# A change to a kernel

A Trainium2 kernel in raw Bass. Each change is traced through the code before it is run; then its result is given, and at the end why.

## The inputs

The reference program's inputs, by name, type and shape:

~~~text
L0_attn_x: float32 [2, 1024, 512]
L0_attn_wq: float32 [512, 512]
L0_attn_wk: float32 [512, 512]
L0_attn_wv: float32 [512, 512]
L0_attn_wo: float32 [512, 512]
L0_ffn_W_base: float32 [512, 512]
L0_ffn_b_base: float32 [512]
L0_ffn_W_router: float32 [8, 512]
L0_ffn_A_stack: float32 [8, 16, 512]
L0_ffn_B_stack: float32 [8, 512, 16]
~~~

## The kernel

This version passes the check below. Parts that the changes do not touch are left out, as marked.

~~~python
from contextlib import ExitStack
import numpy as np
import concourse.bass as bass
from concourse import mybir
F32 = mybir.dt.float32
F32R = mybir.dt.float32r
BF16 = mybir.dt.bfloat16
U32 = mybir.dt.uint32
ACT = mybir.ActivationFunctionType
ALU = mybir.AluOpType
AX = mybir.AxisListType
P = 128
B, S, D = 2, 1024, 512
H, HD = 32, 16
E, R = 8, 16
ER = E * R
KT = D // P
CHUNK = 512
CHUNKS = S // CHUNK
TPC = CHUNK // P
NCH = B * CHUNKS
QH = 4
NG = H // QH
ROUNDS = B * NG
GW = QH * HD
TT = S // P
PARTS = 3
SLOTS = 6
KROWS = SLOTS * HD
MROWS = KROWS + 2
THETA = 10000.0
EPS = 1e-5
SCALE = float(HD) ** -0.5
LORA_SCALE = 32.0 / R
MASKED = -1e30
RING = 3
FLIGHT = 2
PC = 4
TILES = B * TT
WEIGHT_TURNS = KT + 3
STAGED = 16 * (5 + KT)
def max_tasks():
    tasks = []
    for i in [*range(TPC, TT), *range(TPC)]:
        width = (i + 1) * P
        for part, w in enumerate([min(width, CHUNK)] + ([width - CHUNK] if width > CHUNK else [])):
            per = min(QH, CHUNK // w)
            per = 1 if per == 3 else per
            for h in range(0, QH, per):
                tasks.append((i, part, h, per, w))
    return tasks
def preln_block(nc, x, wq, wk, wv, wo, w_base, b_base, w_router, a_stack, b_stack, cos_t, sin_t, consts, out):
    tasks = max_tasks()
    NT = len(tasks)
    units = [(1, j) for j in range(TT)] + [(0, j) for j in range(TPC)]
    NU = len(units)
# ... lines 57 to 61 left out
    LATE = sum(t[0] >= TPC for t in tasks)
    extras, turn_of, given = {}, {}, 0
    for k, piece in enumerate(pieces_of_work):
        upto = NT * sum(spans[:k + 1]) // sum(spans)
        here = []
        for f in range(given, upto):
            here.append(f)
            if f == LATE + 2:
                here.append("M1")
        if piece == (TT + 1, 2):
            here.append("O0")
        given = upto
        extras[piece] = here
    extras["end"] = ["M0", "O1"]
    order = [e for here in extras.values() for e in here]
    turn_of = {e: k for k, e in enumerate(e for e in order if e not in ("O0", "O1"))}
    TURNS = len(turn_of)
    FIRST_TURNS = NT + 2
    BANKS = 3
    assert given == NT and RING % BANKS == 0
    with ExitStack() as ctx:
        def sb(name, shape, dt=F32):
            return ctx.enter_context(nc.sbuf_tensor(name, shape, dt))
        def sem(name):
            return ctx.enter_context(nc.semaphore(name))
# ... lines 87 to 94 left out
        bt_hl = sb("bt_hl", [P, 2, D], F32R)
        bias = sb("bias", [P, D])
        small = sb("small", [P, 280])
        mxp = sb("mxp", [P, QH, TPC, 2])
        nm = sb("nm", [P, CHUNKS, QH, TPC])
        mrow = sb("mrow", [P, CHUNKS, 2, P], BF16)
        rc = sb("rc", [P, CHUNKS, CHUNK // (2 * HD), 1])
        ident = cst[:, 0:P]
        iota = cst[:, 3 * P:3 * P + E]
        KB = 256
        def slicer(tensor):
            return lambda at, n: tensor[:, int(at * KB):int((at + n) * KB)]
        with ExitStack() as stage:
            def own(name, shape, dt=F32):
                return stage.enter_context(nc.sbuf_tensor(name, shape, dt))
# ... lines 110 to 122 left out
        att = sb("att", [P, B * KT, S])
        with ExitStack() as stage:
            region = slicer(stage.enter_context(nc.sbuf_tensor("arena2", [P, 92 * KB], F32)))
        qs = region(0, 24).bitcast(BF16).rearrange("p (s c h n) -> p s c h n", s=RING, c=CHUNKS, h=QH)
        ks = region(24, 24).bitcast(BF16).rearrange("p (s h n) -> p s h n", s=RING, h=QH)
        pr = region(48, 24).rearrange("p (s h n) -> p s h n", s=RING, h=QH)
        vs = region(72, 12).rearrange("p (s j h d) -> p s j h d", s=RING, j=TT, h=QH)
        ot, dn = (region(84 + 4 * k, 4).rearrange("p (c n) -> p c n", c=2) for k in range(2))
        with ExitStack() as stage:
            stage.enter_context(nc.sbuf_tensor("last_slot", [P, 8 * KB], F32))
            at_hl = stage.enter_context(nc.sbuf_tensor("at_hl", [P, FLIGHT, 2, KT, P], F32R))
            xnT_hl = stage.enter_context(nc.sbuf_tensor("xnT_hl", [P, FLIGHT, 2, KT, P], F32R))
            hT_hl = stage.enter_context(nc.sbuf_tensor("hT_hl", [P, FLIGHT, 2, P], F32R))
            region = slicer(stage.enter_context(nc.sbuf_tensor("arena3", [P, 17 * KB], F32)))
        x1, x1b, xn, y3 = (region(4 * k, 4).rearrange("p (u n) -> p u n", u=FLIGHT) for k in range(4))
        h3 = region(16, 1).rearrange("p (u n) -> p u n", u=FLIGHT)
        xr = v_all[:].rearrange("p j (b d) -> p j b d", b=B)
        xrf = v_all[:].rearrange("p j n -> p (j n)")
        ps = ctx.enter_context(nc.psum_tensor("ps", [P, 8, 512], F32))
        pieces = nc.dram_tensor("pieces", [2, PARTS, ROUNDS, QH, HD, S], BF16).ap()
        stats = small[:, 0:24].rearrange("p (t n) -> p t n", t=4)
        mv = small[:, 24:32].rearrange("p (t n) -> p t n", t=4)
        veps = small[:, 32:36]
        rstd = small[:, 36:40]
        mhalf = small[:, 40:44]
        top = small[:, 48:80].rearrange("p (u n) -> p u n", u=4)
# ... lines 149 to 169 left out
        m1_ready, rc_ready = sem("m1_ready"), sem("rc_ready")
# ... lines 171 to 178 left out
        ones_set, vs_ready = sem("ones_set"), sem("vs_ready")
        stack_loaded = [sem(f"stack_loaded{s}") for s in range(RING)]
        rows_loaded = [sem(f"rows_loaded{c}") for c in range(CHUNKS)]
        bank_filled, bank_emptied = sem("bank_filled"), sem("bank_emptied")
        late_reduced, nm_ready = sem("late_reduced"), sem("nm_ready")
        k_scores, exp_done, pv_done = sem("k_scores"), sem("exp_done"), sem("pv_done")
        o_copied, dn_ready, scaled, divided = sem("o_copied"), sem("dn_ready"), sem("scaled"), sem("divided")
        att_stored = [sem(f"att_stored{c}") for c in range(CHUNKS)]
        xr_loaded, tiles_there = sem("xr_loaded"), sem("tiles_there")
        ath_ready, atl_ready, wo_ready = sem("ath_ready"), sem("atl_ready"), sem("wo_ready")
        x1_ready, aggr3, eps3, rstd3, xn3 = (sem(n) for n in ("x1_ready", "aggr3", "eps3", "rstd3", "xn3"))
        xnT_ready, xnh_ready, xnl_ready, ar_ready = (sem(n) for n in ("xnT_ready", "xnh_ready", "xnl_ready", "ar_ready"))
        x1b_ready, gap_ready, ex_ready, h_ready = (sem(n) for n in ("x1b_ready", "gap_ready", "ex_ready", "h_ready"))
        hT_ready, hh_ready, hl_ready = sem("hT_ready"), sem("hh_ready"), sem("hl_ready")
        y_psum, y_read = sem("y_psum"), sem("y_read")
        y_stored = [sem(f"y_stored{u}") for u in range(FLIGHT)]
        TP, QK, VP = (0, 1), (2, 3, 4, 5), (6, 7)
        KS_BANK, RING_BANK, O_BANK = 0, 4, 7
        BASE, WO_BANK, XT_BANK, HT_BANK, AR_BANK = 0, 2, 4, 5, 6
        MAXIMA_DONE = BANKS + FIRST_TURNS + (ROUNDS - 1) * TURNS
        PV_DONE = RING + ROUNDS * NU
        ATT_ROUND = 16 * QH
        def turn(n, e):
            if isinstance(n, int) and n == -1:
                return e if e in range(NT) else NT + ("M1", "M0").index(e)
            return n * TURNS + (FIRST_TURNS + turn_of[e])
        def ring_bank(n, s, e):
            if isinstance(n, int):
                return RING_BANK + turn(n, e) % BANKS
            return RING_BANK + (FIRST_TURNS + s * TURNS + turn_of[e]) % BANKS
        def all_steps(eng, step):
            for t in range(FLIGHT):
                step(t, t)
            with eng.Fori(0, (TILES - 2 * FLIGHT) // FLIGHT) as i:
                for u in range(FLIGHT):
                    step(i * FLIGHT + FLIGHT + u, u)
            for t in range(TILES - FLIGHT, TILES + 2):
                step(t, t % FLIGHT)
        def has(t, ahead):
            return not isinstance(t, int) or 0 <= t + ahead < TILES
        def att_tile(t, u):
            return att[:, u * KT:(u + 1) * KT, bass.ds((t - u) * (P // B), P)]
        def weight_turn(g):
            bank = ps[:, TP[g % 2]]
            if g < KT:
                return wb_hl[:, :, g], bank
            if g == KT:
                return ar_hl[:, :, :, 0:ER], bank.rearrange("p (k n) -> p k n", k=KT)
            if g == KT + 1:
                return ar_hl[:, :, :, ER:ER + E], bank[:, 0:KT * E].rearrange("p (k n) -> p k n", k=KT)
            return bt_hl[:], bank
        def alone(eng):
            eng.sem_inc(carried, 1)
        block = ctx.enter_context(nc.Block())
        xrows = x.rearrange("b (c t p) d -> (b c) p t d", c=CHUNKS, p=P)
        @block.sync
        def _(sp):
            for done in (*stored, *y_stored):
                sp.sem_inc(done, 16)
            for done in att_stored:
                sp.sem_inc(done, ATT_ROUND)
            sp.dma_start(cst[:], consts).then_inc(consts_loaded, 16)
            sp.dma_start(xin, xrows[0]).then_inc(x_loaded, 16)
            for w, src in enumerate((wq, wk, wv)):
                sp.dma_start(w_raw[:, w], src.rearrange("(k p) n -> p k n", p=P)).then_inc(weights_loaded[w], 16)
                if w == 0:
                    sp.dma_start(cs[:, 0], cos_t).then_inc(tables_loaded, 16)
                    sp.dma_start(cs[:, 1], sin_t).then_inc(tables_loaded, 16)
            for k in range(NCH):
                b, c = k // CHUNKS, k % CHUNKS
                for m in range(2 * KT):
# ... lines 250 to 252 left out
                    row = b * NG * GW + (m % KT) * P
                    sp.dma_start(dst[row:row + P, :, c * CHUNK:(c + 1) * CHUNK], pc[:, t % PC]).then_inc(stored[t % PC], 16)
                    if m == 0 and k + 1 < NCH:
                        sp.wait_ge(tp_ready, TPC * (k + 1))
# ... lines 257 to 266 left out
            sp.wait_ge(v_copied, 2 + TPC * NCH)
            def load_round(n, s):
                for qk, dst, use in ((0, qs, (0, 0, 0, 1, 1, 2)), (1, ks, (0, 1, 2, 0, 1, 0))):
                    for slot, part in enumerate(use):
                        src = pieces[qk, part].rearrange("n h d t -> d n h t")[:, bass.ds(n, 1)].rearrange("d n h t -> d (n h) t")
                        if qk == 0:
                            src = src.rearrange("d h (c t) -> d c h t", c=CHUNKS)
                        sp.dma_start(dst[HD * slot:HD * (slot + 1), s], src).then_inc(stack_loaded[s], 16)
            def load_rows(n, s, c):
                sp.wait_ge(bank_emptied, BANKS + turn(n - 1, ("M0", "M1")[c]) + 1)
                for a in range(2):
                    sp.dma_start(qs[KROWS + a:KROWS + a + 1, s, c].rearrange("p h (i t) -> p (h i) t", t=P),
                                 mrow[0:QH * TPC, c, a, :]).then_inc(rows_loaded[c], 16)
            def pack_outputs(n, pair, half, cc):
                sp.wait_ge(divided, 2 * n + cc + 1)
                for h in range(QH):
                    row = half * GW + h * HD
                    dst = att[row:row + HD, bass.ds(pair, 1), cc * CHUNK:(cc + 1) * CHUNK].rearrange("p o n -> p (o n)")
                    sp.dma_start(dst, ot[2 * HD * h:2 * HD * h + HD, cc]).then_inc(att_stored[cc], 16)
            def sp_round(n, u, pair):
                load_rows(n + 1, (u + 1) % RING, 1)
                pack_outputs(n, pair, u % 2, 0)
                load_rows(n + 1, (u + 1) % RING, 0)
                pack_outputs(n, pair, u % 2, 1)
                sp.wait_ge(pv_done, RING + NU * (n + 1))
            for n in range(RING):
                load_round(n, n)
            for c in (1, 0):
                load_rows(0, 0, c)
            PERIOD = 2 * RING
            LOOPED = (ROUNDS - 1 - RING) // PERIOD * PERIOD
            with sp.Fori(0, LOOPED // PERIOD) as i:
                for u in range(PERIOD):
                    n = i * PERIOD + u
                    sp_round(n, u, i * RING + u // 2)
                    load_round(n + RING, u % RING)
            for n in range(LOOPED, ROUNDS - 1):
                sp_round(n, n % PERIOD, n // 2)
                if n + RING < ROUNDS:
                    load_round(n + RING, n % RING)
                if n == ROUNDS - RING:
                    sp.wait_ge(vs_ready, ROUNDS)
                    for b in range(B):
                        for c in range(CHUNKS):
                            rows = x[b, (1 - c) * CHUNK:(2 - c) * CHUNK].rearrange("(j p) d -> p j d", p=P)
                            sp.dma_start(xr[:, c * TPC:(c + 1) * TPC, b], rows).then_inc(xr_loaded, 16)
            for cc in range(CHUNKS):
                pack_outputs(ROUNDS - 1, (ROUNDS - 1) // 2, (ROUNDS - 1) % 2, cc)
                sp.wait_ge(att_stored[cc], ATT_ROUND * (ROUNDS + 1))
                sp.sem_inc(tiles_there, B * TPC)
            for cc in range(CHUNKS):
                with sp.Fori(0, TPC) as i:
                    for b in range(B):
                        sp.wait_ge(y_read, FLIGHT + cc * B * TPC + i * B + b + 1)
                        dst = out[b, (1 - cc) * CHUNK:(2 - cc) * CHUNK].rearrange("(j p) d -> p j d", p=P)[:, bass.ds(i, 1)]
                        sp.dma_start(dst.rearrange("p j d -> p (j d)"), y3[:, b]).then_inc(y_stored[b], 16)
            for done in y_stored:
                sp.wait_ge(done, 16 + 16 * TT)
        @block.gpsimd
        def _(pool):
            nc.gpsimd.memset(mhalf, -0.5).then_inc(half_ready, 1)
            pool.sem_inc(p3_ready, 2)
            pool.wait_ge(half_ready, 1)
            for w in (1, 2):
                pool.wait_ge(wh_ready, w + 1)
                nc.gpsimd.tensor_tensor(w_hl[:, 1, w], w_raw[:, w], w_hl[:, 0, w].bitcast(F32), ALU.subtract).then_inc(
                    wl_ready_pool, 1)
            pool.wait_ge(tables_loaded, 32)
            with pool.Fori(0, B) as b:
                for c in range(CHUNKS):
                    k = b * CHUNKS + c
                    pool.wait_ge(aggr_done, k + 1)
                    alone(pool)
                    nc.gpsimd.tensor_scalar(veps, mv[:, :, 1], EPS, 1.0, ALU.add, ALU.mult).then_inc(eps_added, 1)
                    pool.wait_ge(eps_added, k + 1)
                    nc.gpsimd.tensor_tensor(rstd, veps, mhalf, ALU.pow).then_inc(rstd_ready, 1)
                    for m in range(2 * KT + 2):
                        t = k * 2 * KT + m
                        if m < 2 * KT:
                            pool.wait_ge(qf_ready, t + 1)
                            pool.wait_ge(r1_ready, t + 1)
                            nc.gpsimd.tensor_tensor(ro[:, m % 2], qf[:, m % 2], cs[:, 0, c * CHUNK:(c + 1) * CHUNK],
                                                    ALU.mult).then_inc(t1_ready, 1)
                        if m >= 2:
                            pool.wait_ge(p2_ready, t - 1)
                            v = (m - 2) % PC
                            nc.gpsimd.tensor_tensor(pc[:, v, 2], r1[:, m % 2], pc[:, v, 1], ALU.subtract).then_inc(p3_ready, 1)
            pool.wait_ge(v_copied, 2 + TPC * NCH)
            pool.wait_ge(wt_copied, WEIGHT_TURNS + 1)
            for s in range(PC):
                pool.wait_ge(stored[s], 16 * (1 + NCH * 2 * KT // PC))
            nc.gpsimd.memset(ks[KROWS:MROWS], 1.0).then_inc(ones_set, 1)
            pool.wait_ge(ones_set, 1)
            nc.gpsimd.memset(vs[:, :, :, :, HD:2 * HD], 1.0).then_inc(ones_set, 1)
            def gather_v(n, s):
                src = v_all[:, :, bass.ds(n * GW, GW)].rearrange("p j (h d) -> p j h d", h=QH)
                nc.gpsimd.tensor_copy(vs[:, s, :, :, 0:HD], src).then_inc(vs_ready, 1)
            for n in range(RING):
                gather_v(n, n)
            with pool.Fori(0, (ROUNDS - 1) // RING - 1) as i:
                for u in range(RING):
                    n = i * RING + u
                    pool.wait_ge(pv_done, RING + NU * (n + 1))
                    gather_v(n + RING, u)
            for n in range(ROUNDS - 1 - RING, ROUNDS - 1):
                if n + RING < ROUNDS:
                    pool.wait_ge(pv_done, RING + NU * (n + 1))
                    gather_v(n + RING, n % RING)
            def low_att(t, u):
                pool.wait_ge(ath_ready, t + 1)
                nc.gpsimd.tensor_tensor(at_hl[:, u, 1], att_tile(t, u), at_hl[:, u, 0].bitcast(F32), ALU.subtract).then_inc(
                    atl_ready, 1)
            def pool_step(t, u):
                if has(t, 1):
                    low_att(t + 1, (u + 1) % FLIGHT)
                if has(t, 0):
                    pool.wait_ge(aggr3, t + 1)
                    alone(pool)
                    nc.gpsimd.tensor_scalar(veps[:, u:u + 1], mv[:, u, 1:2], EPS, 1.0, ALU.add, ALU.mult).then_inc(eps3, 1)
                    pool.wait_ge(eps3, t + 1)
                    nc.gpsimd.tensor_tensor(rstd[:, u:u + 1], veps[:, u:u + 1], mhalf[:, 0:1], ALU.pow).then_inc(rstd3, 1)
                    pool.wait_ge(y_read, t + 1)
                    nc.gpsimd.tensor_tensor(x1b[:, u], x1[:, u], bias[:], ALU.add).then_inc(x1b_ready, 1)
            low_att(0, 0)
            pool.sem_inc(x1b_ready, FLIGHT)
            all_steps(pool, pool_step)
        @block.scalar
        def _(act):
            act.sem_inc(v_copied, 2)
            for w in range(3):
                act.wait_ge(weights_loaded[w], 16)
                nc.scalar.copy(w_hl[:, 0, w], w_raw[:, w]).then_inc(wh_ready, 1)
            with act.Fori(0, B) as b:
                for c in range(CHUNKS):
                    k = b * CHUNKS + c
                    for t in range(TPC):
                        act.wait_ge(tp_ready, k * TPC + t + 1)
                        nc.scalar.copy(xT_hl[:, c, 0, :, t * P:(t + 1) * P],
                                       ps[:, TP[t % 2]].rearrange("p (k n) -> p k n", k=KT)).then_inc(xh_ready, 1)
                    for m in range(2 * KT + 2):
                        t = k * 2 * KT + m
                        if m < 2 * KT:
                            act.wait_ge(qk_ready, t + 1)
                            nc.scalar.copy(qf[:, m % 2], ps[:, QK[m % 4]]).then_inc(qf_ready, 1)
                        if 1 <= m <= 2 * KT:
                            v = (m - 1) % PC
                            act.wait_ge(ro_ready, t)
                            act.wait_ge(stored[v], 16 + 16 * (k * (2 * KT // PC) + (m - 1) // PC))
                            nc.scalar.copy(pc[:, v, 0], ro[:, (m - 1) % 2]).then_inc(p1_ready, 1)
                        if m >= 2:
                            act.wait_ge(r1_ready, t + 1)
                            nc.scalar.copy(pc[:, (m - 2) % PC, 1], r1[:, m % 2]).then_inc(p2_ready, 1)
                    for t in range(TPC):
                        act.wait_ge(v_ready, k * TPC + t + 1)
                        nc.scalar.copy(v_all[:, c * TPC + t, bass.ds(b * D, D)], ps[:, VP[t % 2]]).then_inc(v_copied, 1)
            act.wait_ge(staged, STAGED)
            nc.scalar.copy(wo_hl[:, 0], wo_st).then_inc(wth_ready, 1)
            for g in range(WEIGHT_TURNS):
                act.wait_ge(wt_ready, g + 1)
                dst, src = weight_turn(g)
                nc.scalar.copy(dst[:, 0], src).then_inc(wth_ready, 1)
            def exps(n, u, slot):
                c, j = units[u]
                w = CHUNK - max(0, j - c * TPC) * P
                for hp in range(2):
                    act.wait_ge(k_scores, 2 * NU * n + 2 * u + hp + 1)
                    if hp == 0:
                        act.wait_ge(pv_done, NU * n + u + 1)
                    nc.scalar.activation(pr[:, slot, 2 * hp:2 * hp + 2, 0:w], ps[:, KS_BANK + 2 * hp:KS_BANK + 2 * hp + 2, 0:w],
                                         ACT.Exp, scale=SCALE).then_inc(exp_done, 1)
            def copy_output(n, cc, done):
                act.wait_ge(pv_done, RING + NU * n + done)
                act.wait_ge(att_stored[cc], ATT_ROUND * (n + 1))
                nc.scalar.copy(ot[:, cc], ps[:, O_BANK]).then_inc(o_copied, 1)
            def act_round(n):
                for u in range(NU):
                    exps(n, u, u % RING)
                    if u == TT:
                        copy_output(n, 0, TT)
                if isinstance(n, int) and n == ROUNDS - 1:
                    high_att(0, 0)
                copy_output(n, 1, NU)
            def high_att(t, u):
                act.wait_ge(tiles_there, t + 1)
                nc.scalar.copy(at_hl[:, u, 0], att_tile(t, u)).then_inc(ath_ready, 1)
            act.sem_inc(exp_done, 2)
            act.sem_inc(o_copied, 1)
# ... lines 454 to 457 left out
            def act_step(t, u):
                w = (u + 1) % FLIGHT
                if has(t, 1):
                    if not (isinstance(t, int) and t == 0):
                        act.wait_ge(wo_ready, t)
                    high_att(t + 1, w)
                if has(t, -2):
                    act.wait_ge(hT_ready, t - 1)
                    nc.scalar.copy(hT_hl[:, u, 0], ps[:, HT_BANK, 0:P]).then_inc(hh_ready, 1)
                if has(t, -1):
                    act.wait_ge(gap_ready, t)
                    nc.scalar.activation(ex[:, w:w + 1], gap[:, w:w + 1], ACT.Exp).then_inc(ex_ready, 1)
                if has(t, 0):
                    act.wait_ge(xnT_ready, t + 1)
                    nc.scalar.copy(xnT_hl[:, u, 0], ps[:, XT_BANK].rearrange("p (k n) -> p k n", k=KT)).then_inc(xnh_ready, 1)
            all_steps(act, act_step)
        @block.vector
        def _(dve):
            steps = [0]
            def link(ins, base):
                steps[0] += 1
                ins.then_inc(dve_step, 1)
                dve.wait_ge(dve_step, base + steps[0])
# ... lines 481 to 490 left out
            with dve.Fori(0, B) as b:
                for c in range(CHUNKS):
# ... lines 493 to 496 left out
                    for t in range(TPC):
                        dve.wait_ge(stats_done, k * TPC + t + 1)
                        alone(dve)
                        last = nc.vector.bn_aggr(mv[:, t], stats[:, t])
                    last.then_inc(aggr_done, 1)
                    dve.wait_ge(rstd_ready, k + 1)
                    for t in range(TPC):
# ... lines 504 to 531 left out
            for g in range(WEIGHT_TURNS):
                dve.wait_ge(wth_ready, g + 2)
                dst, src = weight_turn(g)
                nc.vector.tensor_tensor(dst[:, 1], src, dst[:, 0].bitcast(F32), ALU.subtract).then_inc(wt_copied, 1)
            dve.sem_inc(bank_emptied, BANKS)
            def maximum(n, s, e):
                i, part, h, per, w = tasks[e]
                dve.wait_ge(bank_filled, turn(n, e) + 1)
                src = ps[:, ring_bank(n, s, e), 0:per * w].rearrange("p (h n) -> p h n", h=per)
                if i < TPC:
                    nc.vector.tensor_reduce(nm[:, 0, h:h + per, i], src, AX.X, ALU.max, negate=True).then_inc(bank_emptied, 1)
                else:
                    nc.vector.tensor_reduce(mxp[:, h:h + per, i - TPC, part], src, AX.X, ALU.max).then_inc(bank_emptied, 1)
                    if e == LATE - 1:
                        dve.wait_ge(bank_emptied, BANKS + turn(n, e) + 1)
                        nc.vector.tensor_reduce(nm[:, 1], mxp[:], AX.X, ALU.max, negate=True).then_inc(nm_ready, 1)
            def split_rows(n, s, e, m):
                c = ("M0", "M1").index(e)
                dve.wait_ge(bank_filled, turn(n, e) + 1)
                if not (isinstance(m, int) and m == 0):
                    dve.wait_ge(rows_loaded[c], m * 32)
                rows = ps[0:QH * TPC, ring_bank(n, s, e), 0:P]
                nc.vector.tensor_copy(mrow[0:QH * TPC, c, 0], rows).then_inc(m1_ready, 1)
                dve.wait_ge(m1_ready, 2 * m + 2 - c)
                nc.vector.tensor_tensor(mrow[0:QH * TPC, c, 1], rows, mrow[0:QH * TPC, c, 0], ALU.subtract).then_inc(
                    bank_emptied, 1)
            def normalise(n, cc):
                dve.wait_ge(o_copied, 2 * n + cc + 2)
                alone(dve)
                nc.vector.transpose(dn[:, cc], ot[:, cc]).then_inc(dn_ready, 1)
                dve.wait_ge(dn_ready, 2 * n + cc + 1)
                blocks = dn[:, cc].rearrange("p (g r) -> p g r", r=2 * HD)
                nc.vector.reciprocal(rc[:, cc], blocks[:, :, HD:HD + 1]).then_inc(rc_ready, 1)
                dve.wait_ge(rc_ready, 2 * n + cc + 1)
                nc.vector.tensor_tensor(blocks[:, :, 0:HD], blocks[:, :, 0:HD], rc[:, cc].broadcast_to([P, CHUNK // (2 * HD), HD]),
                                        ALU.mult).then_inc(scaled, 1)
                dve.wait_ge(scaled, 2 * n + cc + 1)
                nc.vector.transpose(ot[:, cc], dn[:, cc]).then_inc(divided, 1)
            for e in [*range(NT), "M1", "M0"]:
                split_rows(-1, -1, e, 0) if e in ("M1", "M0") else maximum(-1, -1, e)
            with dve.Fori(0, (ROUNDS - 1) // RING) as i:
                for u in range(RING):
                    n = i * RING + u
                    for e in order:
                        if e in ("M1", "M0"):
                            split_rows(n, u, e, n + 1)
                        elif e in ("O0", "O1"):
                            normalise(n, ("O0", "O1").index(e))
                        else:
                            maximum(n, u, e)
            dve.sem_inc(x1_ready, FLIGHT)
            dve.sem_inc(h_ready, FLIGHT)
            dve.sem_inc(y_read, FLIGHT)
            for cc in range(CHUNKS):
                normalise(ROUNDS - 1, cc)
            dve.wait_ge(xr_loaded, 16 * B * CHUNKS)
            dve.wait_ge(staged, STAGED)
            def moments(t, u, base):
                dve.wait_ge(x1b_ready, t + 1)
                dve.wait_ge(wo_ready, t + 1)
                nc.vector.tensor_tensor(x1[:, u], ps[:, WO_BANK + u], residual(t), ALU.add).then_inc(x1_ready, 1)
                dve.wait_ge(x1_ready, FLIGHT + t + 1)
                link(nc.vector.bn_stats(stats[:, u], x1[:, u]), base)
                alone(dve)
                nc.vector.bn_aggr(mv[:, u], stats[:, u]).then_inc(aggr3, 1)
            def residual(t):
                return xrf[:, t * D:(t + 1) * D] if isinstance(t, int) else xrf[:, bass.ds(t * D, D)]
            def top_two(t, u, base):
                dve.wait_ge(ar_ready, t + 1)
                link(nc.vector.tensor_copy(lg[:, u], ps[:, AR_BANK + u, ER:ER + E]), base)
                alone(dve)
                link(nc.vector.max(top[:, u], lg[:, u]), base)
                nc.vector.tensor_tensor(gap[:, u:u + 1], top[:, u, 1:2], top[:, u, 0:1], ALU.subtract).then_inc(gap_ready, 1)
                link(nc.vector.max_index(topi[:, u], top[:, u], lg[:, u]), base)
                link(nc.vector.tensor_copy(idxf[:, u], topi[:, u, 0:2]), base)
            def weigh(t, u, base):
                dve.wait_ge(ex_ready, t + 1)
                link(nc.vector.tensor_scalar(den[:, u:u + 1], ex[:, u:u + 1], 1.0, 1.0 / LORA_SCALE, ALU.add, ALU.mult), base)
                link(nc.vector.reciprocal(w0[:, u:u + 1], den[:, u:u + 1]), base)
                link(nc.vector.tensor_tensor(w1[:, u:u + 1], w0[:, u:u + 1], ex[:, u:u + 1], ALU.mult), base)
                link(nc.vector.tensor_scalar(comb0[:, u], iota, idxf[:, u, 0:1], w0[:, u:u + 1], ALU.is_equal, ALU.mult), base)
                link(nc.vector.tensor_scalar(comb1[:, u], iota, idxf[:, u, 1:2], w1[:, u:u + 1], ALU.is_equal, ALU.mult), base)
                link(nc.vector.tensor_tensor(comb[:, u], comb0[:, u], comb1[:, u], ALU.add), base)
                nc.vector.tensor_tensor(h3[:, u].rearrange("p (e r) -> p e r", e=E),
                                        ps[:, AR_BANK + u, 0:ER].rearrange("p (e r) -> p e r", e=E),
                                        comb[:, u].unsqueeze(2).broadcast_to([P, E, R]), ALU.mult).then_inc(h_ready, 1)
            LINKS = (1, 3 + 1, 6)
# ... lines 619 to 646 left out
            def stored_before(t, u):
                return (t - u) * (16 // FLIGHT)
            all_steps(dve, dve_step_of)
        @block.tensor
        def _(pe):
            mm, tr = nc.tensor.matmul, nc.tensor.transpose
            pe.wait_ge(consts_loaded, 16)
            def three_products(out_ap, stationary, moving, first, last_of_group):
                for p, (a, b) in enumerate(((0, 0), (0, 1), (1, 0))):
                    done = mm(out_ap, stationary(a), moving(b), start=first and p == 0, stop=last_of_group and p == 2)
                return done
# ... lines 658 to 706 left out
            def extra(n, s, e):
                bank = ring_bank(n, s, e)
                pe.wait_ge(bank_emptied, turn(n, e) + 1)
                if e in ("M1", "M0"):
                    c = ("M0", "M1").index(e)
                    if c == 1:
                        pe.wait_ge(nm_ready, n + 2)
                    else:
                        pe.wait_ge(bank_emptied, BANKS + turn(n, NT - 1) + 1)
                    last = tr(ps[0:QH * TPC, bank, 0:P], nm[:, c].rearrange("p h i -> p (h i)"), ident)
                else:
                    i, part, h0, per, w = tasks[e]
                    v = (s + 1) % RING
                    diagonal = part * CHUNK + w == (i + 1) * P
                    for h in range(per):
                        o = ps[:, bank, h * w:(h + 1) * w]
                        last = mm(o, qs[0:KROWS, v, i // TPC, h0 + h, i % TPC * P:(i % TPC + 1) * P],
                                  ks[0:KROWS, v, h0 + h, part * CHUNK:part * CHUNK + w], start=True, stop=not diagonal)
                        if diagonal:
                            last = mm(o[:, w - P:w], ident_b[:], mask_q[:], start=False, stop=True)
                last.then_inc(bank_filled, 1)
            def times_v(n, s, u):
                c, j = units[u]
                q0 = max(0, j - c * TPC) * P
                pe.wait_ge(exp_done, 2 + 2 * NU * n + 2 * u + 2)
                if u == 0:
                    pe.wait_ge(vs_ready, n + 1)
                if j == 0:
                    pe.wait_ge(o_copied, 2 * n + (u > 0) + 1)
                for h in range(QH):
                    last = mm(ps[2 * HD * h:2 * HD * (h + 1), O_BANK, q0:CHUNK], vs[:, s, j, h], pr[:, u % RING, h, 0:CHUNK - q0],
                              start=j == 0, stop=j == last_of[c])
                last.then_inc(pv_done, 1)
            def key_scores(n, s, u, hp):
                c, j = units[u]
                q0 = CHUNK - width[u]
                pe.wait_ge(exp_done, 2 * NU * n + 2 * u + hp + 1)
                for h in (2 * hp, 2 * hp + 1):
                    diagonal = j >= c * TPC
                    o = ps[:, KS_BANK + h]
                    last = mm(o[:, 0:width[u]], ks[0:MROWS, s, h, j * P:(j + 1) * P], qs[0:MROWS, s, c, h, q0:CHUNK],
                              start=True, stop=not diagonal)
                    if diagonal:
                        last = mm(o[:, 0:P], ident_b[:], mask_k[:], start=False, stop=True)
                last.then_inc(k_scores, 1)
            def first_scores(n, s):
                pe.wait_ge(rows_loaded[1], 32 * n + 32)
                for hp in range(2):
                    key_scores(n, s, 0, hp)
            def pe_round(n, s, following=True):
# ... lines 757 to 759 left out
                for u in range(1, NU):
                    if u == TT:
                        pe.wait_ge(rows_loaded[0], 32 * n + 32)
                    for k in range(3):
                        if k < 2:
                            key_scores(n, s, u, k)
                        else:
                            times_v(n, s, u - 1)
                        for e in extras[u, k]:
                            if following and e != "O0":
                                extra(n, s, e)
                times_v(n, s, NU - 1)
                if following:
                    first_scores(n + 1, (s + 1) % RING)
                    extra(n, s, "M0")
            pe.sem_inc(pv_done, RING)
# ... lines 776 to 785 left out
            def pe_step(t, u):
                w = (u + 1) % FLIGHT
                if isinstance(t, int) and t == 1:
                    pe.wait_ge(o_copied, 1 + 2 * ROUNDS)
                if has(t, 0):
                    pe.wait_ge(atl_ready, t + 1)
                    pe.wait_ge(x1_ready, t + 1)
                    for kt in range(KT):
                        last = three_products(ps[:, WO_BANK + u], lambda a: at_hl[:, u, a, kt], lambda a: wo_hl[:, a, kt],
                                              kt == 0, kt == KT - 1)
                    last.then_inc(wo_ready, 1)
                if has(t, -2):
                    pe.wait_ge(h_ready, FLIGHT + t - 1)
# ... lines 799 to 819 left out
_INS = ['L0_attn_x', 'L0_attn_wq', 'L0_attn_wk', 'L0_attn_wv', 'L0_attn_wo', 'L0_ffn_W_base', 'L0_ffn_b_base',
# ... lines 821 to 824 left out
    pair = (np.arange(P) % HD) // 2
# ... lines 826 to 830 left out
    row, col = np.arange(P)[:, None], np.arange(P)[None, :]
# ... lines 832 to 835 left out
def kernel(**inputs):
    import concourse.bacc as bacc
    from concourse.bass_utils import run_bass_kernel_spmd
    nc = bacc.Bacc("TRN2", target_bir_lowering=False, num_devices=1)
    arrays = {f"in_{name}": np.ascontiguousarray(inputs[name]) for name in _INS}
    arrays.update(_shape_constants())
    args = [nc.dram_tensor(n, a.shape, mybir.dt.from_np(a.dtype), kind="ExternalInput").ap() for n, a in arrays.items()]
    args.append(nc.dram_tensor("out", (B, S, D), F32, kind="ExternalOutput").ap())
    preln_block(nc, *args)
    r = run_bass_kernel_spmd(nc, [arrays], core_ids=[0])
    return r.results[0]["out"]
~~~

## The check

Each version is built for the chip and then run in the instruction-level simulator with its race detector on. The run must end, and the outputs must be finite and agree with the reference within bounds. A version can fail by a data race, a semaphore race, a deadlock, NaN or inf, wrong values, a read of memory that it has not written, or a refusal by the build. The simulator fills memory that was never written with NaN and refuses most reads of bytes that still belong to an earlier tile. The race detector takes semaphore waits and drains, with what follows from them, as order. Queue order serves between TensorE's matmuls and transposes, except in the row-tile case below; on another engine it does not order a compute instruction's write after an earlier compute instruction's read, whatever the distance. It also counts as data races, when nothing orders them, two engines on one PSUM bank and 32-partition quadrant, reads included; two matmuls from different row tiles of one tiling mode into one bank and quadrant; and two Pool instructions in which different Q7 cores both read or both write the same 16 partitions, the cores being counted from each operand's start partition. A wait on an engine's compute instruction covers its earlier compute instructions. Most reads of SBUF or PSUM bytes last written under another tensor's name are refused, padding included.

## Change 1, to the kernel above

~~~diff
--- before.py
+++ after.py
@@ -68,13 +68,13 @@
             here.append(f)
             if f == LATE + 2:
                 here.append("M1")
-        if piece == (TT + 1, 2):
-            here.append("O0")
+        if piece == (3, 2):
+            here.append("R")
         given = upto
         extras[piece] = here
-    extras["end"] = ["M0", "O1"]
+    extras["end"] = ["M0"]
     order = [e for here in extras.values() for e in here]
-    turn_of = {e: k for k, e in enumerate(e for e in order if e not in ("O0", "O1"))}
+    turn_of = {e: k for k, e in enumerate(e for e in order if e != "R")}
     TURNS = len(turn_of)
     FIRST_TURNS = NT + 2
     BANKS = 3
@@ -98,7 +98,7 @@
         mxp = sb("mxp", [P, QH, TPC, 2])
         nm = sb("nm", [P, CHUNKS, QH, TPC])
         mrow = sb("mrow", [P, CHUNKS, 2, P], BF16)
-        rc = sb("rc", [P, CHUNKS, CHUNK // (2 * HD), 1])
+        rc = sb("rc", [P, CHUNKS * QH * CHUNK // P])
         ident = cst[:, 0:P]
         iota = cst[:, 3 * P:3 * P + E]
         KB = 256
@@ -127,7 +127,8 @@
         ks = region(24, 24).bitcast(BF16).rearrange("p (s h n) -> p s h n", s=RING, h=QH)
         pr = region(48, 24).rearrange("p (s h n) -> p s h n", s=RING, h=QH)
         vs = region(72, 12).rearrange("p (s j h d) -> p s j h d", s=RING, j=TT, h=QH)
-        ot, dn = (region(84 + 4 * k, 4).rearrange("p (c n) -> p c n", c=2) for k in range(2))
+        ot = region(84, 4).rearrange("p (c n) -> p c n", c=2)
+        rcb = region(88, 4)
         with ExitStack() as stage:
             stage.enter_context(nc.sbuf_tensor("last_slot", [P, 8 * KB], F32))
             at_hl = stage.enter_context(nc.sbuf_tensor("at_hl", [P, FLIGHT, 2, KT, P], F32R))
@@ -139,6 +140,8 @@
         xr = v_all[:].rearrange("p j (b d) -> p j b d", b=B)
         xrf = v_all[:].rearrange("p j n -> p (j n)")
         ps = ctx.enter_context(nc.psum_tensor("ps", [P, 8, 512], F32))
+        outs = nc.dram_tensor("outs", [ROUNDS, QH, 2 * HD, S], F32).ap()
+        recs = nc.dram_tensor("recs", [ROUNDS, QH, S], F32).ap()
         pieces = nc.dram_tensor("pieces", [2, PARTS, ROUNDS, QH, HD, S], BF16).ap()
         stats = small[:, 0:24].rearrange("p (t n) -> p t n", t=4)
         mv = small[:, 24:32].rearrange("p (t n) -> p t n", t=4)
@@ -182,8 +185,10 @@
         bank_filled, bank_emptied = sem("bank_filled"), sem("bank_emptied")
         late_reduced, nm_ready = sem("late_reduced"), sem("nm_ready")
         k_scores, exp_done, pv_done = sem("k_scores"), sem("exp_done"), sem("pv_done")
-        o_copied, dn_ready, scaled, divided = sem("o_copied"), sem("dn_ready"), sem("scaled"), sem("divided")
-        att_stored = [sem(f"att_stored{c}") for c in range(CHUNKS)]
+        o_copied, ot_stored = sem("o_copied"), [sem(f"ot_stored{c}") for c in range(CHUNKS)]
+        dens_loaded, rec_ready, rec_stored = sem("dens_loaded"), sem("rec_ready"), sem("rec_stored")
+        att_loaded, rcb_loaded = ([sem(f"{n}_loaded{v}") for v in range(2)] for n in ("att", "rcb"))
+        divided = sem("divided")
         xr_loaded, tiles_there = sem("xr_loaded"), sem("tiles_there")
         ath_ready, atl_ready, wo_ready = sem("ath_ready"), sem("atl_ready"), sem("wo_ready")
         x1_ready, aggr3, eps3, rstd3, xn3 = (sem(n) for n in ("x1_ready", "aggr3", "eps3", "rstd3", "xn3"))
@@ -197,7 +202,8 @@
         BASE, WO_BANK, XT_BANK, HT_BANK, AR_BANK = 0, 2, 4, 5, 6
         MAXIMA_DONE = BANKS + FIRST_TURNS + (ROUNDS - 1) * TURNS
         PV_DONE = RING + ROUNDS * NU
-        ATT_ROUND = 16 * QH
+        PERIOD = 2 * RING
+        LOOPED = (ROUNDS - 1 - RING) // PERIOD * PERIOD
         def turn(n, e):
             if isinstance(n, int) and n == -1:
                 return e if e in range(NT) else NT + ("M1", "M0").index(e)
@@ -206,9 +212,11 @@
             if isinstance(n, int):
                 return RING_BANK + turn(n, e) % BANKS
             return RING_BANK + (FIRST_TURNS + s * TURNS + turn_of[e]) % BANKS
-        def all_steps(eng, step):
+        def all_steps(eng, step, between=None):
             for t in range(FLIGHT):
                 step(t, t)
+            if between:
+                between()
             with eng.Fori(0, (TILES - 2 * FLIGHT) // FLIGHT) as i:
                 for u in range(FLIGHT):
                     step(i * FLIGHT + FLIGHT + u, u)
@@ -235,8 +243,8 @@
         def _(sp):
             for done in (*stored, *y_stored):
                 sp.sem_inc(done, 16)
-            for done in att_stored:
-                sp.sem_inc(done, ATT_ROUND)
+            for done in ot_stored:
+                sp.sem_inc(done, 16)
             sp.dma_start(cst[:], consts).then_inc(consts_loaded, 16)
             sp.dma_start(xin, xrows[0]).then_inc(x_loaded, 16)
             for w, src in enumerate((wq, wk, wv)):
@@ -277,33 +285,49 @@
                 for a in range(2):
                     sp.dma_start(qs[KROWS + a:KROWS + a + 1, s, c].rearrange("p h (i t) -> p (h i) t", t=P),
                                  mrow[0:QH * TPC, c, a, :]).then_inc(rows_loaded[c], 16)
-            def pack_outputs(n, pair, half, cc):
-                sp.wait_ge(divided, 2 * n + cc + 1)
-                for h in range(QH):
-                    row = half * GW + h * HD
-                    dst = att[row:row + HD, bass.ds(pair, 1), cc * CHUNK:(cc + 1) * CHUNK].rearrange("p o n -> p (o n)")
-                    sp.dma_start(dst, ot[2 * HD * h:2 * HD * h + HD, cc]).then_inc(att_stored[cc], 16)
-            def sp_round(n, u, pair):
+            def store_outputs(n, cc):
+                sp.wait_ge(o_copied, 2 * n + cc + 2)
+                dst = outs[bass.ds(n, 1), :, :, cc * CHUNK:(cc + 1) * CHUNK].rearrange("n h r q -> (n h r) q")
+                sp.dma_start(dst, ot[:, cc]).then_inc(ot_stored[cc], 16)
+            def load_outputs(k, v, n, pair, half, c0, c1):
+                sp.wait_ge(divided, k + 1)
+                for cc in range(c0, c1):
+                    sp.wait_ge(ot_stored[cc], 16 * (n + 2))
+                alone(sp)
+                src = outs[bass.ds(n, 1), :, :, c0 * CHUNK:c1 * CHUNK]
+                dst = att[half * GW:(half + 1) * GW, bass.ds(pair, 1), c0 * CHUNK:c1 * CHUNK].rearrange("p o n -> p (o n)")
+                sp.dma_start(dst, src[:, :, 0:HD].rearrange("n h d q -> (n h) d q")).then_inc(att_loaded[v], 16)
+                sp.wait_ge(rec_ready, k + 1)
+                rows = (c1 - c0) * P // CHUNKS
+                sp.dma_start(rc[0:rows], src[:, :, HD].rearrange("n h (x w) -> (n h) x w", x=rows // QH)).then_inc(
+                    dens_loaded, 16)
+            def spread_reciprocals(k, v, n, half, c0, c1):
+                rows = (c1 - c0) * P // CHUNKS
+                flat = recs[bass.ds(n, 1), :, c0 * CHUNK:c1 * CHUNK].rearrange("n h q -> (n h) q")
+                sp.wait_ge(rec_ready, k + 2)
+                sp.dma_start(flat.rearrange("h (x w) -> h x w", x=rows // QH), rc[0:rows]).then_inc(rec_stored, 16)
+                sp.wait_ge(rec_stored, 16 * (k + 1))
+                src = flat.unsqueeze(1).broadcast_to([QH, HD, (c1 - c0) * CHUNK])
+                sp.dma_start(rcb[half * GW:(half + 1) * GW, c0 * CHUNK:c1 * CHUNK], src).then_inc(rcb_loaded[v], 16)
+            def sp_round(n, u, pair, load=True):
                 load_rows(n + 1, (u + 1) % RING, 1)
-                pack_outputs(n, pair, u % 2, 0)
+                store_outputs(n, 0)
                 load_rows(n + 1, (u + 1) % RING, 0)
-                pack_outputs(n, pair, u % 2, 1)
-                sp.wait_ge(pv_done, RING + NU * (n + 1))
+                store_outputs(n, 1)
+                load_outputs(n, u % 2, n, pair, u % 2, 0, CHUNKS)
+                if load:
+                    sp.wait_ge(pv_done, RING + NU * (n + 1))
+                    load_round(n + RING, u % RING)
+                spread_reciprocals(n, u % 2, n, u % 2, 0, CHUNKS)
             for n in range(RING):
                 load_round(n, n)
             for c in (1, 0):
                 load_rows(0, 0, c)
-            PERIOD = 2 * RING
-            LOOPED = (ROUNDS - 1 - RING) // PERIOD * PERIOD
             with sp.Fori(0, LOOPED // PERIOD) as i:
                 for u in range(PERIOD):
-                    n = i * PERIOD + u
-                    sp_round(n, u, i * RING + u // 2)
-                    load_round(n + RING, u % RING)
+                    sp_round(i * PERIOD + u, u, i * RING + u // 2)
             for n in range(LOOPED, ROUNDS - 1):
-                sp_round(n, n % PERIOD, n // 2)
-                if n + RING < ROUNDS:
-                    load_round(n + RING, n % RING)
+                sp_round(n, n % PERIOD, n // 2, n + RING < ROUNDS)
                 if n == ROUNDS - RING:
                     sp.wait_ge(vs_ready, ROUNDS)
                     for b in range(B):
@@ -311,9 +335,10 @@
                             rows = x[b, (1 - c) * CHUNK:(2 - c) * CHUNK].rearrange("(j p) d -> p j d", p=P)
                             sp.dma_start(xr[:, c * TPC:(c + 1) * TPC, b], rows).then_inc(xr_loaded, 16)
             for cc in range(CHUNKS):
-                pack_outputs(ROUNDS - 1, (ROUNDS - 1) // 2, (ROUNDS - 1) % 2, cc)
-                sp.wait_ge(att_stored[cc], ATT_ROUND * (ROUNDS + 1))
-                sp.sem_inc(tiles_there, B * TPC)
+                last = (ROUNDS - 1) % 2
+                store_outputs(ROUNDS - 1, cc)
+                load_outputs(ROUNDS - 1 + cc, (last + cc) % 2, ROUNDS - 1, (ROUNDS - 1) // 2, last, cc, cc + 1)
+                spread_reciprocals(ROUNDS - 1 + cc, (last + cc) % 2, ROUNDS - 1, last, cc, cc + 1)
             for cc in range(CHUNKS):
                 with sp.Fori(0, TPC) as i:
                     for b in range(B):
@@ -326,6 +351,8 @@
         def _(pool):
             nc.gpsimd.memset(mhalf, -0.5).then_inc(half_ready, 1)
             pool.sem_inc(p3_ready, 2)
+            nc.gpsimd.memset(rc[:], 1.0).then_inc(dens_loaded, 16)
+            pool.sem_inc(divided, 2)
             pool.wait_ge(half_ready, 1)
             for w in (1, 2):
                 pool.wait_ge(wh_ready, w + 1)
@@ -361,17 +388,35 @@
             def gather_v(n, s):
                 src = v_all[:, :, bass.ds(n * GW, GW)].rearrange("p j (h d) -> p j h d", h=QH)
                 nc.gpsimd.tensor_copy(vs[:, s, :, :, 0:HD], src).then_inc(vs_ready, 1)
+            def divide(k, v, pair, half, c0, c1):
+                pool.wait_ge(att_loaded[v], (k - v) * 8 + 16)
+                pool.wait_ge(rcb_loaded[v], (k - v) * 8 + 16)
+                pool.wait_ge(divided, k + 2)
+                cols = slice(c0 * CHUNK, c1 * CHUNK)
+                rows = slice(half * GW, (half + 1) * GW)
+                a = att[rows, bass.ds(pair, 1), cols].rearrange("p o n -> p (o n)")
+                nc.gpsimd.tensor_tensor(a, a, rcb[rows, cols], ALU.mult).then_inc(divided, 1)
+            def pool_round(n, u, pair, gather=True):
+                if gather:
+                    pool.wait_ge(pv_done, RING + NU * (n + 1))
+                    pool.wait_ge(divided, n + 2)
+                    gather_v(n + RING, u % RING)
+                pool.wait_ge(vs_ready, n + RING + 1 if gather else ROUNDS)
+                divide(n, u % 2, pair, u % 2, 0, CHUNKS)
             for n in range(RING):
                 gather_v(n, n)
-            with pool.Fori(0, (ROUNDS - 1) // RING - 1) as i:
-                for u in range(RING):
-                    n = i * RING + u
-                    pool.wait_ge(pv_done, RING + NU * (n + 1))
-                    gather_v(n + RING, u)
-            for n in range(ROUNDS - 1 - RING, ROUNDS - 1):
-                if n + RING < ROUNDS:
-                    pool.wait_ge(pv_done, RING + NU * (n + 1))
-                    gather_v(n + RING, n % RING)
+            with pool.Fori(0, LOOPED // PERIOD) as i:
+                for u in range(PERIOD):
+                    pool_round(i * PERIOD + u, u, i * RING + u // 2)
+            for n in range(LOOPED, ROUNDS - 1):
+                pool_round(n, n % PERIOD, n // 2, n + RING < ROUNDS)
+            def divide_last(cc):
+                k = ROUNDS - 1 + cc
+                if cc == 1:
+                    pool.wait_ge(x1b_ready, FLIGHT + FLIGHT)
+                divide(k, k % 2, (ROUNDS - 1) // 2, (ROUNDS - 1) % 2, cc, cc + 1)
+                pool.wait_ge(divided, 2 + k + 1)
+                pool.sem_inc(tiles_there, B * TPC)
             def low_att(t, u):
                 pool.wait_ge(ath_ready, t + 1)
                 nc.gpsimd.tensor_tensor(at_hl[:, u, 1], att_tile(t, u), at_hl[:, u, 0].bitcast(F32), ALU.subtract).then_inc(
@@ -387,9 +432,10 @@
                     nc.gpsimd.tensor_tensor(rstd[:, u:u + 1], veps[:, u:u + 1], mhalf[:, 0:1], ALU.pow).then_inc(rstd3, 1)
                     pool.wait_ge(y_read, t + 1)
                     nc.gpsimd.tensor_tensor(x1b[:, u], x1[:, u], bias[:], ALU.add).then_inc(x1b_ready, 1)
+            divide_last(0)
             low_att(0, 0)
             pool.sem_inc(x1b_ready, FLIGHT)
-            all_steps(pool, pool_step)
+            all_steps(pool, pool_step, lambda: divide_last(1))
         @block.scalar
         def _(act):
             act.sem_inc(v_copied, 2)
@@ -436,15 +482,13 @@
                                          ACT.Exp, scale=SCALE).then_inc(exp_done, 1)
             def copy_output(n, cc, done):
                 act.wait_ge(pv_done, RING + NU * n + done)
-                act.wait_ge(att_stored[cc], ATT_ROUND * (n + 1))
+                act.wait_ge(ot_stored[cc], 16 * (n + 1))
                 nc.scalar.copy(ot[:, cc], ps[:, O_BANK]).then_inc(o_copied, 1)
             def act_round(n):
                 for u in range(NU):
                     exps(n, u, u % RING)
                     if u == TT:
                         copy_output(n, 0, TT)
-                if isinstance(n, int) and n == ROUNDS - 1:
-                    high_att(0, 0)
                 copy_output(n, 1, NU)
             def high_att(t, u):
                 act.wait_ge(tiles_there, t + 1)
@@ -470,6 +514,7 @@
                 if has(t, 0):
                     act.wait_ge(xnT_ready, t + 1)
                     nc.scalar.copy(xnT_hl[:, u, 0], ps[:, XT_BANK].rearrange("p (k n) -> p k n", k=KT)).then_inc(xnh_ready, 1)
+            high_att(0, 0)
             all_steps(act, act_step)
         @block.vector
         def _(dve):
@@ -555,18 +600,10 @@
                 dve.wait_ge(m1_ready, 2 * m + 2 - c)
                 nc.vector.tensor_tensor(mrow[0:QH * TPC, c, 1], rows, mrow[0:QH * TPC, c, 0], ALU.subtract).then_inc(
                     bank_emptied, 1)
-            def normalise(n, cc):
-                dve.wait_ge(o_copied, 2 * n + cc + 2)
+            def reciprocals(k, rows=P):
+                dve.wait_ge(dens_loaded, 16 * (k + 2))
                 alone(dve)
-                nc.vector.transpose(dn[:, cc], ot[:, cc]).then_inc(dn_ready, 1)
-                dve.wait_ge(dn_ready, 2 * n + cc + 1)
-                blocks = dn[:, cc].rearrange("p (g r) -> p g r", r=2 * HD)
-                nc.vector.reciprocal(rc[:, cc], blocks[:, :, HD:HD + 1]).then_inc(rc_ready, 1)
-                dve.wait_ge(rc_ready, 2 * n + cc + 1)
-                nc.vector.tensor_tensor(blocks[:, :, 0:HD], blocks[:, :, 0:HD], rc[:, cc].broadcast_to([P, CHUNK // (2 * HD), HD]),
-                                        ALU.mult).then_inc(scaled, 1)
-                dve.wait_ge(scaled, 2 * n + cc + 1)
-                nc.vector.transpose(ot[:, cc], dn[:, cc]).then_inc(divided, 1)
+                nc.vector.reciprocal(rc[0:rows], rc[0:rows]).then_inc(rec_ready, 1)
             for e in [*range(NT), "M1", "M0"]:
                 split_rows(-1, -1, e, 0) if e in ("M1", "M0") else maximum(-1, -1, e)
             with dve.Fori(0, (ROUNDS - 1) // RING) as i:
@@ -575,15 +612,16 @@
                     for e in order:
                         if e in ("M1", "M0"):
                             split_rows(n, u, e, n + 1)
-                        elif e in ("O0", "O1"):
-                            normalise(n, ("O0", "O1").index(e))
+                        elif e == "R":
+                            reciprocals(n - 1)
                         else:
                             maximum(n, u, e)
             dve.sem_inc(x1_ready, FLIGHT)
             dve.sem_inc(h_ready, FLIGHT)
             dve.sem_inc(y_read, FLIGHT)
+            reciprocals(ROUNDS - 2)
             for cc in range(CHUNKS):
-                normalise(ROUNDS - 1, cc)
+                reciprocals(ROUNDS - 1 + cc, P // CHUNKS)
             dve.wait_ge(xr_loaded, 16 * B * CHUNKS)
             dve.wait_ge(staged, STAGED)
             def moments(t, u, base):
@@ -766,7 +804,7 @@
                         else:
                             times_v(n, s, u - 1)
                         for e in extras[u, k]:
-                            if following and e != "O0":
+                            if following and e != "R":
                                 extra(n, s, e)
                 times_v(n, s, NU - 1)
                 if following:
~~~

### Trace

1. Hunks in order.
 - The extras schedule drops O0/O1 and puts "R" at piece (3, 2).
 - `rc` becomes `[P, 32]` and `dn` becomes `rcb = region(88, 4)`.
 - DRAM gains `outs` and `recs`.
 - Semaphores: out go `dn_ready`, `scaled` and two `att_stored`. In come two `ot_stored`, `dens_loaded`, `rec_ready`, `rec_stored`, two `att_loaded` and two `rcb_loaded`.
 - `PERIOD`/`LOOPED` move outward, and `all_steps` gains `between`.
 - SP stores `ot`, reloads numerators into `att` and denominators into `rc`, then spreads reciprocals into `rcb`.
 - Pool gets the `rc` memset, `divide`, `pool_round` and `divide_last`.
 - ACT waits on `ot_stored`, and `high_att(0, 0)` moves after the rounds.
 - DVE replaces `normalise` by `reciprocals`. PE skips "R".

2. Shapes. `rc` has 2·4·512/128 = 32 columns, as before. A full round gives rows = 128, x = 32, w = 1024/32 = 32. A half gives rows = 64, x = 16, w = 512/16 = 32. `ot[:, cc]` is [128, 512], and `(n h r)` is 1·4·32 = 128. The numerator source [4, 16, 1024] meets 64 rows of `att`. Differing ranks of equal count also occur in `load_rows` ([1, 16, 128] against [16, 128]). `rcb` is [128, 1024], the exact bytes of `dn`. Space does not grow.

3. Is the arithmetic the same? `vs[..., HD:2*HD]` is 1, so PSUM row 32h+16 holds the sum, and `src[:, :, HD]` picks it. Head h, dim d goes to row half·64 + 16h + d, the removed code's row. The columns keep `cc*CHUNK`, with the output still using `1 - cc`. Values agree.

4. Denominator chain. The memset takes `dens_loaded` to 16. DVE round 0 runs `reciprocals(-1)`, which waits 16 and leaves `rec_ready` 1. SP load 0 waits `rec_ready` 1, and its DMA takes `dens_loaded` to 32. `reciprocals(0)` waits 32 and leaves 2. `spread(0)` waits 2, stores, and waits `rec_stored` 16. Load 1 waits 2 and may overwrite `rc`, because the store has been waited on. Middle, k=7: dens 144, rec 9, stored 128. The DVE loop ends at n=14 with k=13, then 14, 15 and 16 follow: dens 256, 272, 288, and rec 16, 17, 18. SP's k=16 asks `rec_ready` 17 then 18 and `rec_stored` 272. All are reached.

5. Can two increments meet one `dens_loaded` wait? The next DMA is issued only after `rec_ready` shows the previous wait passed, and the memset precedes `reciprocals(-1)` likewise. Only one DMA at a time is in flight on `dens_loaded`. The Trainium skill's DMA page warns of early partial increments when two share one; that case does not arise here. `ot_stored[cc]` is also single: ACT's copy n waits 16(n+1) before SP can store n.

6. The memset's completion increment is 16 on a compute instruction. The overview speaks of compute semaphores by 1. The printed code shows sequencer increments of 16, but no compute instruction of 16. The value is consistent with its waits; builder acceptance is not shown and stays a small risk.

7. `divided` starts at 2, and divide k waits k+2 and leaves k+3. Load k waits k+1, so divide(k-2), the last reader of the same `rcb` half, is finished before `spread(k)` writes. `att_loaded[v]`: k=0 and 1 want 16, k=2 and 3 want 32, k=15 wants 128 (eight odd loads), k=16 with v=0 wants 144 (eight even loads plus the last). Load k+2 comes after divide k, so these waits are unambiguous.

8. Last halves: k=15 and 16 both use half 1, with columns 0:512 and 512:1024. Load 16 waits `divided` 17, meaning divide(14), not 15. Does `spread(16)` hit `rcb` bytes still read? Divide 15 reads columns 0:512 only; columns 512:1024 were last read by divide 13. The regions are disjoint, in `att` as well.

9. Pool cores. Divide on rows 64:128 is counted from partition 64, while gather covers all partitions, so the core owners differ. Gather after divide: `pool.wait_ge(divided, n + 2)`. Divide after gather: `vs_ready` n+RING+1, which is 4 at n=0 after three initial gathers and gather 3; at n=13 it is ROUNDS = 16, reached at n=12. Divide after divide: k+2. `divide_last(0)` is followed by a wait on 18 before `low_att`. `divide_last(1)` waits `x1b_ready` 4 = 2 + steps 0 and 1, whose increment covers the earlier `low_att(2)`, pow and adds. It is followed by a wait on 19. No unordered pair is left.

10. Deadlock? `spread(n)` blocks SP until DVE round n+1 reaches R. PE round n+1 needs both `rows_loaded`, already issued by `load_rows(n+1)`, and slot n+2, loaded in `sp_round(n-1)`. ACT's copy n+1 needs store n, also issued. DVE at R in round n+1 needs load n, which needs `o_copied` 2n+3, `divided` n+1 and `rec_ready` n+1; none waits on later DVE work. Divide n-1 needs `spread(n-1)`, already done. Any M1 before R in DVE round n+1 asks `rows_loaded[1]` 32(n+2), loaded in `sp_round(n)` before the spread. No cycle.

11. End. SP's load 16 and spread 16 need only ACT's copy (`o_copied` 33 = 1+32) and `reciprocals(16)`, which DVE runs before its steps. Pool's steps 0 and 1 before `divide_last(1)` need tiles 0 to 2. `tiles_there` is 8 after `divide_last(0)`. Tiles 0 to 7 have (t-u)·64 ≤ 384, within columns 0:512, and earlier rounds are divided through both halves. Tile 8 waits 9, which the second increment supplies.

12. Removed waits. `sp_round` for n=13 and 14 no longer waits `pv_done`. The rows for round 15 go to slot 0, last used by round 12, whose `pv_done` was waited at n=12. Round 14's rows go to slot 2, round 11's. `xr` still waits `vs_ready` 16. The moved `high_att(0, 0)` writes `at_hl` at KiB 8 to 16, over `qs` slot 1 rather than slot 0 of round 15, and now later than before. `ot` and `rcb` lie at 84 to 92, clear of the final tensors, which end at 43.

13. First accesses to reused memory. `rcb` and `att` are DMA-written after `o_copied`, `bank_emptied` and `pv_done`, the last carrying `vs_ready`; this covers ACT, DVE, PE and Pool work from the first phase. Every `rcb` half is fully written before its divide. `ot` is whole because `j == 0` starts all 512 columns on all four 32-row groups. `recs` and `outs` are read only after their store semaphores reach full count. Pool touches only SBUF operands.

14. Left out: the lines building `pieces_of_work`. PE indexes `extras[u, k]` for u from 1 and k 0 to 2, so (3, 2) exists. `turn_of` has the same members, so the ring banks and 3-bank rotation keep their numbering. DVE's removed PSUM-free work leaves bank waits alone.

15. No fault has been found. The riskiest new access is Pool's in-place divide of `att` beside full-width gathers and SP's refills of `rcb`; it is closed by `pool.wait_ge(divided, n + 2)` before the gather, `pool.wait_ge(divided, k + 2)`, the `vs_ready` wait and `sp.wait_ge(divided, k + 1)`. The remaining doubt is builder acceptance of the new DMA patterns and the increment of 16. The forecast is a pass.

Verdict before the run: it passes the check (chance of passing: 83 in 100).

### Result

The version passed the check.

## Why change 1 passed

A near version failed with a semaphore race:

~~~text
SemaphoreRace: SP (I-347) increments semaphore 162:att_loaded from 16 to 32 and is not ordered after Pool (I-1155)'s wait for it >= 16, which can be met by SP (I-244) (incremented it to 16) and also by this update: on hardware the wait may pass after either.
~~~

From that version to this one (the hunks that bear on the fault; 2 others are left out):

~~~diff
--- before.py
+++ after.py
@@ -188,5 +188,6 @@
         o_copied, ot_stored = sem("o_copied"), [sem(f"ot_stored{c}") for c in range(CHUNKS)]
         dens_loaded, rec_ready, rec_stored = sem("dens_loaded"), sem("rec_ready"), sem("rec_stored")
-        att_loaded, rcb_loaded, divided = sem("att_loaded"), sem("rcb_loaded"), sem("divided")
+        att_loaded, rcb_loaded = ([sem(f"{n}_loaded{v}") for v in range(2)] for n in ("att", "rcb"))
+        divided = sem("divided")
         xr_loaded, tiles_there = sem("xr_loaded"), sem("tiles_there")
         ath_ready, atl_ready, wo_ready = sem("ath_ready"), sem("atl_ready"), sem("wo_ready")
@@ -289,15 +290,17 @@
                 dst = outs[bass.ds(n, 1), :, :, cc * CHUNK:(cc + 1) * CHUNK].rearrange("n h r q -> (n h r) q")
                 sp.dma_start(dst, ot[:, cc]).then_inc(ot_stored[cc], 16)
-            def load_outputs(k, n, pair, half, c0, c1):
+            def load_outputs(k, v, n, pair, half, c0, c1):
+                sp.wait_ge(divided, k + 1)
                 for cc in range(c0, c1):
                     sp.wait_ge(ot_stored[cc], 16 * (n + 2))
+                alone(sp)
                 src = outs[bass.ds(n, 1), :, :, c0 * CHUNK:c1 * CHUNK]
                 dst = att[half * GW:(half + 1) * GW, bass.ds(pair, 1), c0 * CHUNK:c1 * CHUNK].rearrange("p o n -> p (o n)")
-                sp.dma_start(dst, src[:, :, 0:HD].rearrange("n h d q -> (n h) d q")).then_inc(att_loaded, 16)
+                sp.dma_start(dst, src[:, :, 0:HD].rearrange("n h d q -> (n h) d q")).then_inc(att_loaded[v], 16)
                 sp.wait_ge(rec_ready, k + 1)
                 rows = (c1 - c0) * P // CHUNKS
                 sp.dma_start(rc[0:rows], src[:, :, HD].rearrange("n h (x w) -> (n h) x w", x=rows // QH)).then_inc(
                     dens_loaded, 16)
-            def spread_reciprocals(k, n, half, c0, c1):
+            def spread_reciprocals(k, v, n, half, c0, c1):
                 rows = (c1 - c0) * P // CHUNKS
                 flat = recs[bass.ds(n, 1), :, c0 * CHUNK:c1 * CHUNK].rearrange("n h q -> (n h) q")
@@ -305,7 +308,6 @@
                 sp.dma_start(flat.rearrange("h (x w) -> h x w", x=rows // QH), rc[0:rows]).then_inc(rec_stored, 16)
                 sp.wait_ge(rec_stored, 16 * (k + 1))
-                sp.wait_ge(divided, k + 1)
                 src = flat.unsqueeze(1).broadcast_to([QH, HD, (c1 - c0) * CHUNK])
-                sp.dma_start(rcb[half * GW:(half + 1) * GW, c0 * CHUNK:c1 * CHUNK], src).then_inc(rcb_loaded, 16)
+                sp.dma_start(rcb[half * GW:(half + 1) * GW, c0 * CHUNK:c1 * CHUNK], src).then_inc(rcb_loaded[v], 16)
             def sp_round(n, u, pair, load=True):
                 load_rows(n + 1, (u + 1) % RING, 1)
@@ -313,9 +315,9 @@
                 load_rows(n + 1, (u + 1) % RING, 0)
                 store_outputs(n, 1)
-                load_outputs(n, n, pair, u % 2, 0, CHUNKS)
+                load_outputs(n, u % 2, n, pair, u % 2, 0, CHUNKS)
                 if load:
                     sp.wait_ge(pv_done, RING + NU * (n + 1))
                     load_round(n + RING, u % RING)
-                spread_reciprocals(n, n, u % 2, 0, CHUNKS)
+                spread_reciprocals(n, u % 2, n, u % 2, 0, CHUNKS)
             for n in range(RING):
                 load_round(n, n)
@@ -336,6 +338,6 @@
                 last = (ROUNDS - 1) % 2
                 store_outputs(ROUNDS - 1, cc)
-                load_outputs(ROUNDS - 1 + cc, ROUNDS - 1, (ROUNDS - 1) // 2, last, cc, cc + 1)
-                spread_reciprocals(ROUNDS - 1 + cc, ROUNDS - 1, last, cc, cc + 1)
+                load_outputs(ROUNDS - 1 + cc, (last + cc) % 2, ROUNDS - 1, (ROUNDS - 1) // 2, last, cc, cc + 1)
+                spread_reciprocals(ROUNDS - 1 + cc, (last + cc) % 2, ROUNDS - 1, last, cc, cc + 1)
             for cc in range(CHUNKS):
                 with sp.Fori(0, TPC) as i:
@@ -387,7 +389,8 @@
                 src = v_all[:, :, bass.ds(n * GW, GW)].rearrange("p j (h d) -> p j h d", h=QH)
                 nc.gpsimd.tensor_copy(vs[:, s, :, :, 0:HD], src).then_inc(vs_ready, 1)
-            def divide(k, n, pair, half, c0, c1):
-                pool.wait_ge(att_loaded, 16 * (k + 1))
-                pool.wait_ge(rcb_loaded, 16 * (k + 1))
+            def divide(k, v, pair, half, c0, c1):
+                pool.wait_ge(att_loaded[v], (k - v) * 8 + 16)
+                pool.wait_ge(rcb_loaded[v], (k - v) * 8 + 16)
+                pool.wait_ge(divided, k + 2)
                 cols = slice(c0 * CHUNK, c1 * CHUNK)
                 rows = slice(half * GW, (half + 1) * GW)
~~~

The place where it could most easily have broken is Pool's wait on the numerator load. In the near version every load incremented one `att_loaded`, and `load_outputs` waited only on `ot_stored` before starting that DMA. Its `divided` wait stood later, in `spread_reciprocals`. So the second increment, 16 to 32, was ordered after nothing that follows Pool's wait for 16. The message says exactly that; SP I-244 and I-347 are likely the loads of rounds 0 and 1, and Pool I-1155 the wait in `divide(0)`.

This version splits the counts by parity and puts `sp.wait_ge(divided, k + 1)` first. `divided` starts at 2 and divide k leaves k+3. The next load on the same semaphore, k+2, waits for k+3, so it follows divide k and its wait. Divide k asks `(k - v) * 8 + 16`: 16 for k=0 and 1, 128 for 15, 144 for 16. `rcb_loaded` is protected alike.

The deciding rule is the message's: an increment that could also satisfy a wait must be ordered after that wait, or after the increments that the wait counts; here it was ordered after neither. The Trainium skill's DMA page gives the chip's side: two DMAs in flight on one semaphore let early engine completions of the later one fill the earlier one's count. Harm from the near version on a chip was not run.

The trace in hindsight. The forecast was right. Step 7 decided it: `divided` at k+3, the loads of one parity kept apart, and the counts 16, 32, 128 and 144 all recount correctly.

Step 11 is false in "need only ACT's copy and `reciprocals(16)`". `load_outputs` for k=16 also waits for `divided` 17, left by `divide(14)`, as step 8 says. That divide precedes `divide_last(0)`, so no cycle follows.

The result settles step 6's doubt about the memset's increment of 16, and step 15's about the DMA patterns, for build and simulator. Step 14 rested on the left-out `pieces_of_work`; steps 10 and 11 rest partly on unprinted lines of `pe_round`, `pe_step` and `dve_step_of`.

To carry over. When a change adds repeated DMAs that a consumer on another engine counts, check that each later DMA on the same semaphore that the consumer's wait does not count is issued only after something that follows that wait, or after a wait for the full count of the earlier DMAs; where two must be in flight and are waited for apart, check that they use separate semaphores and recount the targets, the split last round included.
